# A change to a kernel

A Trainium2 kernel in raw Bass. Each change is traced through the code before it is run; then its result is given, and at the end why.

## The inputs

From the reference program:

~~~python
kernel_name = 'mk_conv_seq_d4_conv_nchw512_r2_d8dd5d'
~~~

The reference program's inputs, by name, type and shape:

~~~text
x: float32 [16, 256, 32, 32]
L0_conv_Wq: float32 [128, 256]
L0_conv_bq: float32 [128]
L0_conv_Wk: float32 [128, 256]
L0_conv_bk: float32 [128]
L0_conv_Wv: float32 [128, 256]
L0_conv_bv: float32 [128]
L0_conv_Wr: float32 [256, 128]
L0_conv_br: float32 [256]
L0_conv_gamma: float32 [256]
L0_conv_beta: float32 [256]
L0_conv_running_mean: float32 [256]
L0_conv_running_var: float32 [256]
L1_conv_gn_scale: float32 [256]
L1_conv_gn_bias: float32 [256]
L1_conv_w_qkv: float32 [768, 256]
L1_conv_b_qkv: float32 [768]
L1_conv_w_proj: float32 [256, 256]
L1_conv_b_proj: float32 [256]
L2_conv_norm1_w: float32 [256]
L2_conv_norm1_b: float32 [256]
L2_conv_kv_w: float32 [512, 256]
L2_conv_kv_b: float32 [512]
L2_conv_norm2_w: float32 [256]
L2_conv_norm2_b: float32 [256]
L2_conv_out_w: float32 [256, 256]
L2_conv_out_b: float32 [256]
L3_conv_bias: float32 [256]
L3_conv_up_filter: float32 [12]
L3_conv_down_filter: float32 [12]
~~~

## The kernel

This version passes the check below. Parts that the changes do not touch are left out, as marked.

~~~python
from contextlib import ExitStack
import concourse.bass as bass
from concourse import mybir
ALU = mybir.AluOpType
ACT = mybir.ActivationFunctionType
AX_X = mybir.AxisListType.X
F32 = mybir.dt.float32
F32R = mybir.dt.float32r
B, C, H, W = 16, 256, 32, 32
P = 128
CT = C // P
N = H * W
HALF = N // 2
NT = N // P
CR = C // 2
Q4 = 4
HEADS, DH = 8, 32
GROUPS4 = HEADS // Q4
UNITS = GROUPS4 * 2
STACK = 3 * DH
# ... lines 21 to 24 left out
REACH = 3
# ... lines 26 to 28 left out
VEC = {}
for _name, _n in (("bq", 1), ("bk", 1), ("bv", 1), ("br", CT), ("gamma", CT), ("beta", CT), ("mean", CT), ("var", CT),
                  ("gn1_scale", CT), ("gn1_bias", CT), ("b_qk", 2 * GROUPS4), ("b_proj", CT),
                  ("gn2_scale", CT), ("gn2_bias", CT), ("gn3_scale", CT), ("gn3_bias", CT)):
    VEC[_name] = (sum(n for _, n in VEC.values()), _n)
NVEC = sum(n for _, n in VEC.values())
# ... lines 35 to 45 stand in the diff
    48: ["up0", "up1"], 49: ["up2", "up3"], 50: ["up4", "up5"], 51: ["up6", "up7"],
    52: ["dn00"], 53: ["dn01"], 54: ["dn02"], 55: ["dn03"],
# ... lines 48 to 50 left out
OF_B, OF_J = ("q1", "k1", "v1"), ("l0", "corr", "soft", "av", "wr", "stats1", "norm1", "q0", "k0", "v0")
FIRST = [name for names in SIDE.values() for name in names if name.startswith(OF_J)]
def beside(n, i, j):
    for name in SIDE.get(n, ()):
        if name == "copy_x" or name.startswith(OF_B) or (i is not None and not name.startswith(OF_J)) \
                or (j is not None and name.startswith(OF_J)):
# ... lines 57 to 64 stand in the diff
def number(image):
    return image[0] + image[1] if isinstance(image, tuple) else image
def chain_kernel(nc, x, weights, vectors, rows, filters, consts, out):
    with ExitStack() as ctx:
# ... lines 69 to 76 stand in the diff
        ps = ctx.enter_context(nc.psum_tensor("ps", [P, 8, HALF], F32))
        wq0 = sb("wq0", [P, CT, 3 * CR])
# ... lines 79 to 102 left out
        gve = sb("gve", [P, 3, CT])
        rstd = sb("rstd", [P, 3, CT])
# ... lines 105 to 124 stand in the diff
            hi1 = sb("hi1", [P, 2, N], F32R, over=own)
            lo1 = sb("lo1", [P, 2, N], F32R, over=own)
# ... lines 127 to 157 left out
        def v(name, i=0):
            at = VEC[name][0]
            return vec[:, at + i:at + i + 1]
        def vv(name):
            at, n = VEC[name]
            return vec[:, at:at + n]
        def both(at=6):
# ... lines 165 to 169 left out
        prep_p = signal("prep_p", 0)
# ... lines 171 to 175 left out
        corr0 = signal("corr0", 1)
# ... lines 177 to 181 left out
        av0 = signal("av0", 1)
# ... lines 183 to 193 left out
        lo1_ok = signal("lo1_ok", 8)
        stack_ok = [signal(f"stack_ok{g}", 6 * Q4, 16) for g in range(GROUPS4)]
        v1_mm = signal("v1_mm", 2)
# ... lines 197 to 214 stand in the diff
        xn2_ok = signal("xn2_ok", 2)
        ones2 = signal("ones2", 1)
# ... lines 217 to 243 left out
        o3_ok = signal("o3_ok", 2)
        stored = signal("stored", 2, 16)
# ... lines 246 to 256 stand in the diff
            with eng.Fori(1, B - 1) as b:
                period((b, 0), (b, -1), (b, 1))
            period(B - 1, B - 2, None)
            last(B - 1)
        def copied(eng, n, *images):
            if n % 4 or not isinstance(images[0], tuple):
                return images
            register = eng.alloc_register(f"image_at_step{n}")
# ... lines 265 to 279 stand in the diff
                for ct in range(CT):
                    sp.dma_start(xb[:, ct, :], x[number(j), ct * P:(ct + 1) * P, :]).then_inc(x_in.sem, 16)
            def copy_x(b, i, j):
                if i is not None:
                    sp.wait_ge(xn2_ok.sem, xn2_ok(i, 2))
                sp.dma_start(xa[:, :, :], xb[:, :, :]).then_inc(xa_in.sem, 16)
                if j is not None:
                    sp.wait_ge(xa_in.sem, xa_in(b, 1))
                    load(j)
            def stack(b, before, g, part):
                sp.wait_ge(hi1_ok.sem, hi1_ok(b, 2 * (2 * g + part + 1)))
                sp.wait_ge(lo1_ok.sem, lo1_ok(b, 2 * (2 * g + part + 1)))
                if before is not None:
                    sp.wait_ge(s_mm.sem, s_mm(before, STEPS * Q4 // 2 * (g + 1)))
                for h in range(Q4):
                    for r, of in enumerate(((hi1, lo1, hi1), (hi1, hi1, lo1))[part]):
                        at = slice(DH * r, DH * r + DH)
                        src = of[DH * h:DH * h + DH, part, :]
                        if part:
                            sp.dma_start(ks[at, g * Q4 + h, :].bitcast(F32), src.bitcast(F32))\
                              .then_inc(stack_ok[g].sem, 16)
                        else:
                            sp.dma_start(qs[at, 2 * g:2 * g + 2, h, :].bitcast(F32),
# ... lines 303 to 309 stand in the diff
                sp.wait_ge(o3_ok.sem, o3_ok(i, ct + 1))
                sp.dma_start(out[number(i), ct * P:(ct + 1) * P, :], o3[:, ct, :]).then_inc(stored.sem, 16)
            def side(name, b, i, j):
                if name == "copy_x":
                    copy_x(b, i, j)
                elif name in ("q1", "k1"):
                    stack(b, i, 1, int(name == "k1"))
                elif name in ("q0", "k0"):
                    stack(j, b, 0, int(name == "k0"))
                elif name in ("dn03", "dn13"):
                    store(i, int(name[2]))
# ... lines 321 to 333 left out
            def last(i):
                for names in SIDE.values():
                    for name in names:
                        if not name.startswith(OF_B + OF_J) and name != "copy_x":
                            side(name, None, i, None)
            periods(sp, first, period, last)
            sp.wait_ge(stored.sem, stored(B, 0))
        @block.gpsimd
        def _(pool):
            pool.memset(minus_half[:, :], -0.5).then_inc(prep_p.sem, 1)
            pool.wait_ge(prep_p.sem, 1)
            pool.memset(ks[STACK:STACK + 1, :, :].bitcast(F32), 1.0).then_inc(prep_p.sem, 1)
# ... lines 346 to 368 stand in the diff
                        if not name.startswith(OF_B + OF_J):
                            side(name, None, i, None)
            periods(pool, first, period, last)
        @block.vector
        def _(dve):
            dve.wait_ge(consts_in.sem, 16 * len(loads))
            dve.wait_ge(prep_p.sem, PREP_P)
            done = 0
            def prepared(ins):
                nonlocal done
                done += 1
                ins.then_inc(prep_v.sem, 1)
# ... lines 381 to 384 left out
            for r in range(WIN):
                ins = dve.tensor_scalar(dn_m[:, r * W:(r + 1) * W], dn_w[:, :], dn_h[:, r:r + 1], None, ALU.mult)
# ... lines 387 to 392 left out
            dve.wait_ge(prep_v.sem, done)
            prepared(dve.tensor_tensor(add0[:, :], add0[:, :], inv0[:, :], ALU.mult))
            dve.wait_ge(prep_v.sem, done)
            dve.tensor_tensor(add0[:, :], add0[:, :], vv("beta"), ALU.add).then_inc(prep_v.sem, 1)
            assert done + 1 == PREP_V + 1, done
            dve.wait_ge(prep_v.sem, done + 1)
# ... lines 399 to 406 left out
            def stats(n, i, src, ct):
                step, last = stepper(n, i, ct)
                for half in range(2):
                    ins = dve.bn_stats(st6[:, n, ct, half, :], src[:, ct, half * HALF:(half + 1) * HALF])
# ... lines 411 to 415 left out
                for ct in range(CT):
                    ins = dve.bn_aggr(mv[:, n, ct, :], st6[:, n, ct, :, :])
# ... lines 418 to 444 left out
            def turn(j, m):
                dst, pattern = ((qT0, "p (h w) -> p h w"), (kT0, "p (h w) -> p h w"), (vT0, "p (h w) -> p w h"))[m]
                dve.wait_ge(l0_sb.sem, l0_sb(j, m + 1))
                dve.transpose(dst[:, :, :], slots0[:, m % 2, :].rearrange(pattern, h=H)).then_inc(tr0.sem, 1)
# ... lines 449 to 456 left out
            def weights0(j):
# ... lines 458 to 461 left out
                dve.reciprocal(sum0[:, :], sum0[:, :]).then_inc(sum0_ok.sem, 1)
            def result0(j):
                dve.wait_ge(sum0_ok.sem, sum0_ok(j, 2))
                dve.wait_ge(av0.sem, av0(j, 1))
                dve.tensor_tensor(y0, ps[:, 6:8, :].rearrange("p a (c n) -> p (a c) n", n=32),
                                  sum0[:, :].unsqueeze(2).to_broadcast([P, 32, 32]), ALU.mult).then_inc(y0_ok.sem, 1)
# ... lines 468 to 470 left out
            def residual0(j, ct):
                dve.wait_ge(wr_mm.sem, wr_mm(j, ct + 1))
                dve.scalar_tensor_tensor(out=xb[:, ct, :], in0=both(), scalar=inv0[:, ct:ct + 1], in1=xb[:, ct, :],
                                         op0=ALU.mult, op1=ALU.add).then_inc(res0.sem, 1)
                dve.wait_ge(res0.sem, res0(j, ct + 1))
                dve.tensor_scalar(xb[:, ct, :], xb[:, ct, :], add0[:, ct:ct + 1], None, ALU.add).then_inc(x1_ok.sem, 1)
            def low(b, g, part):
                k = 2 * g + part
                for hf in range(2):
                    at = slice(hf * HALF, (hf + 1) * HALF)
                    dve.wait_ge(hi1_ok.sem, hi1_ok(b, 2 * k + hf + 1))
                    dve.scalar_tensor_tensor(out=lo1[:, part, at], in0=ps[:, 6 + hf, :], scalar=v("b_qk", k),
                                             in1=hi1[:, part, at].bitcast(F32), op0=ALU.add, op1=ALU.subtract)\
                        .then_inc(lo1_ok.sem, 1)
            def values_in(b, g):
                dve.wait_ge(v1_mm.sem, v1_mm(b, g + 1))
                for m in range(2):
                    dve.tensor_tensor(vo[:, 4 * m:4 * m + 4, g * Q4:(g + 1) * Q4, 0:DH],
                                      ps[:, 6 + m, :].rearrange("p (s h d) -> p s h d", s=4, d=DH),
                                      rowc[:, g * P:(g + 1) * P].rearrange("p (s h d) -> p s h d", s=1, d=DH)
                                      .to_broadcast([P, 4, Q4, DH]), ALU.add).then_inc(v1_ok.sem, 1)
            def max_steps(b, m, pair):
                k = 4 * (2 * (m % 2) + pair) + m % NT // 2
# ... lines 494 to 532 stand in the diff
                dve.scalar_tensor_tensor(out=xa[:, ct, :], in0=both(), scalar=v("b_proj", ct), in1=xa[:, ct, :],
                                         op0=ALU.add, op1=ALU.add).then_inc(x2_ok.sem, 1)
            def kv_in(i, m):
                if m == 0:
                    dve.memset(v2[:, :, C:C + 1], 1.0).then_inc(ones2.sem, 1)
                for t in (2 * m, 2 * m + 1):
                    dve.wait_ge(kv_mm.sem, kv_mm(i, t + 1))
                    dve.tensor_tensor(k2[:, t, :], ps[:, 6 + t % 2, 0:C], rowc[:, C:2 * C], ALU.add).then_inc(kv_ok.sem, 1)
                    dve.tensor_tensor(v2[:, t, 0:C], ps[:, 6 + t % 2, C:2 * C], rowc[:, 2 * C:3 * C],
                                      ALU.add).then_inc(kv_ok.sem, 1)
            def k_maxima(i, b, m):
# ... lines 544 to 547 left out
                dve.tensor_reduce(cmx[:, m * P:(m + 1) * P], k2[:, :, m * P:(m + 1) * P].rearrange("p t d -> p d t"),
                                  AX_X, ALU.max).then_inc(cmx_ok.sem, 1)
            def q_maxima(m):
                at = slice(4 * m, 4 * m + 4)
                dve.tensor_reduce(rmx[:, at], k2[:, at, :], AX_X, ALU.max, negate=True).then_inc(rmx_ok.sem, 1)
# ... lines 553 to 559 left out
            def k_less_max(i, m):
                at = slice(4 * m, 4 * m + 4)
                dve.wait_ge(cmb_ok.sem, cmb_ok(i, 1))
                dve.wait_ge(qe_ok.sem, qe_ok(i, 4 * m + 4))
                dve.tensor_tensor(k2[:, at, :], k2[:, at, :], cmx[:, :].unsqueeze(1).to_broadcast([P, 4, C]),
                                  ALU.subtract).then_inc(ksub.sem, 1)
# ... lines 566 to 591 left out
            def side(name, b, i, j):
# ... lines 593 to 664 left out
            def first():
                for name in FIRST:
                    side(name, None, None, 0)
                for m in range(NT):
                    max_steps(0, m, 0)
# ... lines 670 to 676 stand in the diff
            def period(b, i, j):
# ... lines 678 to 686 stand in the diff
                        if m < STEPS:
# ... lines 688 to 702 stand in the diff
                    for name in names:
                        if not name.startswith(OF_B + OF_J):
                            side(name, None, i, None)
            periods(dve, first, period, last)
        @block.scalar
        def _(act):
            act.wait_ge(consts_in.sem, 16 * len(loads))
            act.wait_ge(prep_v.sem, PREP_V + 1)
            def exponentials(b, i, n, pair):
                for h in (2 * pair, 2 * pair + 1):
                    k = Q4 * n + h
                    if h == 0:
                        if n > 0:
# ... lines 716 to 734 stand in the diff
                    act.wait_ge(stack_ok[1].sem, stack_ok[1](b, 6 * Q4))
                if m == 2:
                    act.wait_ge(tr0.sem, tr0(j, 1))
                act.activation(slots0[:, m % 2, :], both(), ACT.Identity, bias=v(("bq", "bk", "bv")[m]))\
                    .then_inc(l0_sb.sem, 1)
            def high(b, g, part):
                k = 2 * g + part
                for hf in range(2):
# ... lines 743 to 745 left out
                    act.activation(hi1[:, part, hf * HALF:(hf + 1) * HALF], ps[:, 6 + hf, :], ACT.Identity,
                                   bias=v("b_qk", k)).then_inc(hi1_ok.sem, 1)
            def side(name, b, i, j):
                digit = int(name[-1]) if name[-1].isdigit() else None
                if name in ("l0q", "l0k", "l0v"):
                    qkv0(j, b, "qkv".index(name[2]))
                elif name == "soft1":
                    act.wait_ge(sub0.sem, sub0(j, 1))
                    act.activation(e0, e0, ACT.Exp).then_inc(exp0.sem, 1)
                elif name in ("q0", "k0"):
                    high(j, 0, int(name == "k0"))
                elif name in ("q1", "k1"):
                    high(b, 1, int(name == "k1"))
                elif name in ("qe0", "qe1"):
                    act.wait_ge(rmx_ok.sem, rmx_ok(i, digit + 1))
                    for t in range(4 * digit, 4 * digit + 4):
                        act.activation(qe[:, t, :], k2[:, t, :], ACT.Exp, bias=rmx[:, t:t + 1],
                                       accum_out=qsum[:, t:t + 1]).then_inc(qe_ok.sem, 1)
                elif name in ("kexp0", "kexp1"):
                    at = slice(4 * digit, 4 * digit + 4)
                    act.wait_ge(ksub.sem, ksub(i, digit + 1))
                    act.activation(k2[:, at, :], k2[:, at, :], ACT.Exp).then_inc(ke_ok.sem, 1)
                elif name in ("o20", "o21"):
                    act.wait_ge(o2_mm.sem, o2_mm(i, digit + 1))
                    act.activation(o2[:, digit, :], both(), ACT.Copy).then_inc(o2_ok.sem, 1)
                elif name == "gelu":
                    act.wait_ge(gn_v[2].sem, gn_v[2](i, 12))
                    for ct in range(CT):
                        act.activation(o2[:, ct, :], o2[:, ct, :], ACT.Gelu, bias=gb[:, 2, ct:ct + 1],
                                       scale=ga[:, 2, ct:ct + 1]).then_inc(g2_ok.sem, 1)
                elif name.startswith("up"):
                    f = int(name[2:])
                    act.wait_ge(up_mm.sem, up_mm(i, f + 1))
                    act.activation(up3[:, 4 * (f % 8):4 * (f % 8) + 4, :].rearrange("p s c -> p (s c)"),
                                   ps[:, 6 + f % 2, :], ACT.Relu, scale=(1.0 - SLOPE) * ROOT2).then_inc(relu_ok.sem, 1)
                elif name in ("dn03", "dn13"):
                    ct = int(name[2])
                    act.wait_ge(dn_mm.sem, dn_mm(i, ct + 1))
                    act.activation(o3[:, ct, :], both(), ACT.Copy).then_inc(o3_ok.sem, 1)
# ... lines 785 to 811 stand in the diff
                            side(name, None, i, None)
            periods(act, first, period, last)
        @block.tensor
        def _(pe):
            pe.wait_ge(consts_in.sem, 16 * len(loads))
            pe.wait_ge(prep_p.sem, PREP_P)
            pe.wait_ge(prep_v.sem, PREP_V + 1)
            def product(dst, pairs):
                for n, (lhsT, rhs) in enumerate(pairs):
                    ins = pe.matmul(dst, lhsT, rhs, start=(n == 0), stop=(n == len(pairs) - 1))
                return ins
            def both_halves(weights, src, signal):
                for hf in range(2):
                    ins = product(ps[:, 6 + hf, :], [(w, s[:, hf * HALF:(hf + 1) * HALF]) for w, s in zip(weights, src)])
                ins.then_inc(signal.sem, 1)
# ... lines 827 to 831 left out
            def logits(b, n, pair, i):
                u, s = n // NT, n % NT
                for h in (2 * pair, 2 * pair + 1):
                    k = Q4 * n + h
                    if k >= 2:
                        pe.wait_ge(p_ok.sem, p_ok(b, k - 1))
                    elif i is not None:
                        pe.wait_ge(p_ok.sem, p_ok(i, STEPS * Q4 + k - 1))
                    if s == 0 and h == 0:
                        pe.wait_ge(row_in.sem, row_in(b, u + 1))
                    pe.matmul(ps[:, k % 2, :], ks[0:STACK + 1, (u // 2) * Q4 + h, s * P:(s + 1) * P],
                              qs[0:STACK + 1, u, h, :], start=True, stop=True).then_inc(s_mm.sem, 1)
            def max_products(b, m, pair, i=None):
                u, s = m // NT, m % NT
                if m in (0, STEPS // 2) and pair == 0:
                    pe.wait_ge(stack_ok[u // 2].sem, stack_ok[u // 2](b, 6 * Q4))
# ... lines 848 to 884 stand in the diff
                ins.then_inc(av_mm.sem, 1)
            def qkv0(b, i, j, m):
                if m == 0:
# ... lines 888 to 890 left out
                    elif b is not None:
                        pe.wait_ge(v1_ok.sem, v1_ok(b, 4))
# ... lines 893 to 897 left out
            def scores0(i, j, q):
# ... lines 899 to 902 left out
                for c in range(8 * q, 8 * q + 8):
                    for r in range(Q4):
                        at = slice(32 * r, 32 * r + 32)
                        ins = pe.matmul(ps[at, 6 + c // 16, 32 * (c % 16):32 * (c % 16) + 32],
                                        qT0[at, :, c], kT0[at, :, c], start=True, stop=True)
                if q == Q4 - 1:
                    ins.then_inc(corr0.sem, 1)
            def values0(i, j, q):
# ... lines 911 to 916 left out
                for c in range(8 * q, 8 * q + 8):
                    for r in range(Q4):
                        at = slice(32 * r, 32 * r + 32)
                        ins = pe.matmul(ps[at, 6 + c // 16, 32 * (c % 16):32 * (c % 16) + 32],
                                        pT0[at, c, :], vT0[at, :, c], start=True, stop=True)
                if q == Q4 - 1:
                    ins.then_inc(av0.sem, 1)
# ... lines 924 to 931 left out
            def qk1(b, i, g, part):
# ... lines 933 to 937 left out
                elif part == 0:
                    pe.wait_ge(v1_ok.sem, v1_ok(b, 2))
                    if i is not None:
                        pe.wait_ge(o3_ok.sem, o3_ok(i, 0))
                for hf in range(2):
                    if part == 1:
                        pe.wait_ge(lo1_ok.sem, lo1_ok(b, 2 * (k - 1) + hf + 1))
                    if part == 1 and hf == 1 and g == 0 and i is not None:
                        pe.wait_ge(gn_v[2].sem, gn_v[2](i, 6))
# ... lines 947 to 954 stand in the diff
                    ins = product(ps[:, 6 + t // 4, (t % 4) * P:(t % 4 + 1) * P],
                                  [(xn1[:, kt, t * P:(t + 1) * P], wv1[:, kt, g * P:(g + 1) * P]) for kt in range(CT)])
                ins.then_inc(v1_mm.sem, 1)
# ... lines 958 to 964 stand in the diff
                else:
                    pe.wait_ge(x2_ok.sem, x2_ok(i, 1))
                both_halves([wp1[:, kt, ct * P:(ct + 1) * P] for kt in range(CT)], channel_tiles(att1), proj_mm)
# ... lines 968 to 975 left out
            def maxima_turned(i):
                pe.wait_ge(cmx_ok.sem, cmx_ok(i, CT))
                for ct in range(CT):
                    ins = pe.transpose(ps[:, 6, ct * P:(ct + 1) * P], cmx[:, ct * P:(ct + 1) * P], ident[:, :])
                ins.then_inc(cmt_mm.sem, 1)
            def maxima_spread(i):
                pe.wait_ge(cmc_ok.sem, cmc_ok(i, 1))
                for ct in range(CT):
                    ins = pe.matmul(ps[:, 7, ct * P:(ct + 1) * P], cmc[:, ct:ct + 1].to_broadcast([P, P]),
                                    ident[:, :], start=True, stop=True)
                ins.then_inc(cmb_mm.sem, 1)
# ... lines 987 to 993 left out
            def q_turned(i, j, m):
# ... lines 995 to 1000 left out
                for hf in range(2):
                    if m == 1:
                        pe.wait_ge(qc_ok.sem, qc_ok(i, 1 + hf))
                    for t in range(4):
                        ins = pe.transpose(ps[:, 6 + hf, t * P:(t + 1) * P], qe[:, 4 * hf + t, m * P:(m + 1) * P],
# ... lines 1006 to 1015 left out
            def z_product(i, j, m):
# ... lines 1017 to 1022 left out
                for s in range(2):
                    at = slice((2 * m + s) * P, (2 * m + s + 1) * P)
# ... lines 1025 to 1027 left out
                    for kt in range(CT):
                        ins = pe.matmul(ps[:, 6 + m % 2, s * C + kt * P:s * C + (kt + 1) * P], xn2[:, kt, at],
                                        ident[:, :], start=False, stop=True, skip_group_check=True)
                ins.then_inc(z_mm.sem, 1)
            def up(i, f):
# ... lines 1033 to 1039 left out
                for m in range(4):
# ... lines 1041 to 1043 left out
                    ins = product(ps[:, 6 + f % 2, m * P:(m + 1) * P],
                                  [(up_m[:, k, :], z3[:, s, ct * P:(ct + 1) * P]) for s, k in tiles])
                ins.then_inc(up_mm.sem, 1)
            def down(i, ct, part):
                if part == 0:
                    pe.wait_ge(up_ok.sem, up_ok(i, 8 * ct + 8))
                for t in range(8 * part, 8 * part + 8):
                    lo, hi = max(t - REACH, 0), min(t + REACH + 1, H)
                    for bank in range(2):
# ... lines 1053 to 1055 left out
                        at = (r - (t - REACH)) * W
                        ins = pe.matmul(ps[:, 6 + bank, (r - 16 * bank) * W:(e - 16 * bank) * W],
# ... lines 1058 to 1060 left out
                if part == 3:
                    ins.then_inc(dn_mm.sem, 1)
            def side(name, b, i, j):
# ... lines 1064 to 1078 left out
                elif name in ("q1", "k1"):
                    qk1(b, i, 1, int(name == "k1"))
                elif name == "v0":
                    v1(j, i, 0)
                elif name == "v1":
                    v1(b, i, 1)
# ... lines 1085 to 1092 stand in the diff
                        pe.wait_ge(lo1_ok.sem, lo1_ok(j, 2))
                    average(2, i, avg16)
                elif name.startswith("kv"):
                    kv(i, digit)
                elif name == "kmaxT":
                    maxima_turned(i)
                elif name == "spread":
                    maxima_spread(i)
                elif name in ("context0", "context1"):
# ... lines 1102 to 1112 left out
            def first():
                for name in FIRST:
                    side(name, None, None, 0)
                for m in range(NT):
# ... lines 1117 to 1123 stand in the diff
            def period(b, i, j):
                for n in range(STEPS):
                    b, i, j = copied(pe, n, b, i, j)
# ... lines 1127 to 1134 stand in the diff
                        elif j is not None:
                            max_products(j, m - STEPS, pair, b)
                        if pair == 0 and (n or i is not None):
                            of, before = (b, n - 1) if n else (i, STEPS - 1)
# ... lines 1139 to 1148 stand in the diff
                            side(name, None, i, None)
            periods(pe, first, period, last)
def kernel(x, **w):
    import numpy as np
    import concourse.bacc as bacc
    from concourse.bass_utils import run_bass_kernel_spmd
    def tiles(a):
        a = np.asarray(a)
        return np.ascontiguousarray(a.reshape(-1, P, a.shape[-1]).transpose(1, 0, 2))
# ... lines 1158 to 1163 left out
    arrays = {"x": np.ascontiguousarray(x.reshape(B, C, N))}
# ... lines 1165 to 1182 left out
    lane = np.arange(P)
    h4, w4 = lane // W, lane % W
    r, d, e = (i.reshape(-1) for i in np.meshgrid(np.arange(4), np.arange(-1, 2), np.arange(2), indexing="ij"))
    up = a[L3 + "up_filter"]
    arrays["up_h"] = toeplitz(up, 2 * (4 * d[None] + h4[:, None]) - (2 * r + e)[None] + 6)
    arrays["up_w"] = toeplitz(up, 2 * w4[:, None] - np.arange(UPH)[None] + 6)
    down = a[L3 + "down_filter"]
    e2, w2 = lane // UPH, lane % UPH
# ... lines 1191 to 1204 stand in the diff
    chain_kernel(nc, ap["x"], ap, ap["vectors"], ap["rows"], ap, ap, out)
    got = run_bass_kernel_spmd(nc, [{"in_" + k: t for k, t in arrays.items()}], core_ids=[0])
    return got.results[0]["out"].reshape(B, C, H, W)
~~~

## The check

Each version is built for the chip and then run in the instruction-level simulator with its race detector on. The run must end, and the outputs must be finite and agree with the reference within bounds. A version can fail by a data race, a semaphore race, a deadlock, NaN or inf, wrong values, a read of memory that it has not written, or a refusal by the build. The simulator fills memory that was never written with NaN and refuses most reads of bytes that still belong to an earlier tile.

## Change 1, to the kernel above

~~~diff
--- before.py
+++ after.py
@@ -35,11 +35,11 @@
 LEAD = 2
 STEPS = UNITS * NT
 SIDE = {
-    0: ["q1"], 1: ["k1"], 3: ["proj0"], 4: ["proj1"], 5: ["stats2a"], 6: ["stats2b", "v1"], 7: ["norm2a"],
-    8: ["norm2b", "copy_x"], 9: ["kv0"], 10: ["kv1"], 11: ["kv2"], 12: ["kv3"], 13: ["kmax0"], 14: ["kmax1"],
-    15: ["kmaxT", "rmax0"], 16: ["spread", "rmax1"], 17: ["l0q", "qe0"], 18: ["l0k", "qe1"], 19: ["l0v", "ksub0"],
-    20: ["corr0", "kexp0", "ksub1"], 21: ["corr1", "kexp1"], 22: ["corr2", "corr3", "qn"], 23: ["soft0"],
-    24: ["soft1"], 25: ["context0"], 26: ["soft2", "context1"], 27: ["av0"], 28: ["av1"], 29: ["av2", "av3"],
+    0: ["q1"], 1: ["k1"], 3: ["v1"], 5: ["proj0"], 6: ["proj1"], 7: ["stats2a"], 8: ["stats2b"], 9: ["norm2a"],
+    10: ["norm2b", "copy_x"], 11: ["kv0"], 12: ["kv1"], 13: ["kv2"], 14: ["kv3"], 15: ["kmax0"], 16: ["kmax1"],
+    17: ["kmaxT", "rmax0"], 18: ["spread", "rmax1"], 19: ["l0q", "qe0"], 20: ["l0k", "qe1"], 21: ["l0v", "ksub0"],
+    22: ["corr0", "corr1", "kexp0", "ksub1"], 23: ["corr2", "corr3", "kexp1"], 24: ["qn", "soft0"], 25: ["soft1"],
+    26: ["context0"], 27: ["soft2", "context1"], 28: ["av0", "av1"], 29: ["av2", "av3"],
     31: ["qT0"], 32: ["qT1"], 33: ["wr0"], 34: ["wr1"], 35: ["o20", "stats1a"], 36: ["o21", "stats1b"],
     37: ["norm1a", "stats3a"], 38: ["norm1b", "stats3b"], 39: ["q0"], 40: ["norm3a", "k0"], 41: ["norm3b"],
     42: ["v0", "gelu"], 44: ["z0"], 45: ["z1"], 46: ["z2"], 47: ["z3"],
@@ -57,8 +57,8 @@
             yield name
 START = 1
 class Signal:
-    def __init__(self, sem, per_image, size=1):
-        self.sem, self.per_image, self.size = sem, per_image, size
+    def __init__(self, sem, per_image, size=1, ahead=0):
+        self.sem, self.per_image, self.size, self.ahead = sem, per_image, size, ahead
     def __call__(self, image, k):
         image, away = image if isinstance(image, tuple) else (image, 0)
         return image * (self.per_image * self.size) + ((away * self.per_image + k) * self.size + START)
@@ -69,8 +69,8 @@
         def sb(name, shape, dt=F32, over=None):
             return (over or ctx).enter_context(nc.sbuf_tensor(name, shape, dt))
         looped = []
-        def signal(name, per_image, size=1):
-            made = Signal(ctx.enter_context(nc.semaphore(name)), per_image, size)
+        def signal(name, per_image, size=1, ahead=0):
+            made = Signal(ctx.enter_context(nc.semaphore(name)), per_image, size, ahead)
             if per_image:
                 looped.append(made)
             return made
@@ -105,20 +105,17 @@
         ga = sb("ga", [P, 3, CT])
         gma = sb("gma", [P, 3, CT])
         gb = sb("gb", [P, 3, CT])
-        pick = sb("pick", [8 * Q4, 4, P])
+        ones = sb("ones", [P, DH])
         spare = sb("spare", [P, 1])
         xn1 = sb("xn1", [P, CT, N])
         ks = sb("ks", [P, HEADS, N], F32R)
         qs = sb("qs", [P, UNITS, Q4, HALF], F32R)
         vo = sb("vo", [P, NT, HEADS, DH])
         mxh = sb("mxh", [P, 4 * Q4, 2])
-        sumh = sb("sumh", [P, 2, 4 * Q4, 2])
-        apart = sb("apart", [P, 4 * Q4, 2])
-        rsum = sb("rsum", [P, 4 * Q4])
         stat = sb("stat", [P, 2, 4 * Q4])
         mrow = sb("mrow", [4 * Q4, P], F32R)
-        srow = sb("srow", [8 * Q4, P])
         prob = sb("prob", [P, 2, Q4, HALF])
+        total = sb("total", [P, Q4, HALF])
         recs = sb("recs", [P, HALF])
         att1 = sb("att1", [P, GROUPS4, N])
         with ExitStack() as own:
@@ -197,18 +194,17 @@
         v1_ok = signal("v1_ok", 4)
         max_mm = signal("max_mm", STEPS * Q4)
         max_ok = signal("max_ok", STEPS * Q4)
-        sum_ok = signal("sum_ok", STEPS * Q4)
-        join_v = signal("join_v", UNITS * 2)
-        apart_ok = signal("apart_ok", UNITS)
-        rec_ok = signal("rec_ok", UNITS * 3)
+        join_v = signal("join_v", UNITS)
+        total_ok = signal("total_ok", STEPS * Q4, ahead=Q4)
+        sum_mm = signal("sum_mm", UNITS)
+        raw_ok = signal("raw_ok", UNITS)
+        rec_ok = signal("rec_ok", UNITS)
         row_mm = signal("row_mm", UNITS)
-        row_ok = signal("row_ok", UNITS * 2)
+        row_ok = signal("row_ok", UNITS)
         row_in = signal("row_in", UNITS, 16)
         s_mm = signal("s_mm", STEPS * Q4)
         p_ok = signal("p_ok", STEPS * Q4)
         av_mm = signal("av_mm", STEPS)
-        spread_mm = signal("spread_mm", UNITS)
-        spread_ok = signal("spread_ok", UNITS)
         att_ok = signal("att_ok", UNITS)
         proj_mm = signal("proj_mm", 2)
         x2_ok = signal("x2_ok", 2)
@@ -246,11 +242,11 @@
         loads = [(wq0, weights["wq0"]), (wr0, weights["wr0"]), (wqk1, weights["wqk1"]), (wv1, weights["wv1"]),
                  (wp1, weights["wp1"]), (wkv2, weights["wkv2"]), (wo2, weights["wo2"]), (vec, vectors),
                  (rowc, rows), (ident, consts["ident"]), (avg8, consts["avg8"]), (avg16, consts["avg16"]),
-                 (pick, consts["pick"]),
                  (up_h, filters["up_h"]), (up_w, filters["up_w"]), (dn_h, filters["dn_h"]), (dn_w, filters["dn_w"])]
         PREP_V = 27
-        PREP_P = 5
-        MAX_BANKS = (2, 3, 5)
+        PREP_P = 6
+        MAX_BANKS = (2, 3)
+        ROW_BANK = 5
         def periods(eng, first, period, last):
             first()
             period(0, None, 1)
@@ -265,15 +261,15 @@
             eng.reg_mov(register, images[0][0])
             copy = eng.snap(register, min_val=1, max_val=B - 2)
             return [(copy, away) for _, away in images]
-        def spread_bank(t):
-            return MAX_BANKS[(Q4 * NT * ((t + 1) % UNITS) + 2) % 3]
+        def added(n, pair):
+            return Q4 * (n + 1) + 2 * pair + 2
         def turn_at(n):
             return (n - 1) // NT + 1 if n % NT == NT - LEAD else None
         block = ctx.enter_context(nc.Block())
         @block.sync
         def _(sp):
             for made in looped:
-                sp.sem_inc(made.sem, START)
+                sp.sem_inc(made.sem, START + made.ahead)
             for dst, src in loads:
                 sp.dma_start(dst[:, 0:WIN] if dst is dn_h else dst[tuple(slice(None) for _ in dst.shape)], src).then_inc(consts_in.sem, 16)
             def load(j):
@@ -303,7 +299,7 @@
                                          src.bitcast(F32).rearrange("p (a n) -> p a n", a=2))\
                               .then_inc(stack_ok[g].sem, 16)
             def rows_in(b, u):
-                sp.wait_ge(row_ok.sem, row_ok(b, 2 * u + 1))
+                sp.wait_ge(row_ok.sem, row_ok(b, u + 1))
                 sp.dma_start(qs[STACK:STACK + 1, u % UNITS, :, :].bitcast(F32), mrow[:, :].bitcast(F32))\
                     .then_inc(row_in.sem, 16)
             def store(i, ct):
@@ -346,23 +342,35 @@
             pool.wait_ge(prep_p.sem, 2)
             pool.memset(stat[:, :, :], 1.0).then_inc(prep_p.sem, 1)
             pool.wait_ge(prep_p.sem, 3)
+            pool.memset(ones[:, :], 1.0).then_inc(prep_p.sem, 1)
+            pool.wait_ge(prep_p.sem, 4)
             pool.wait_ge(consts_in.sem, 16 * len(loads))
             pool.tensor_scalar(inv0[:, :], vv("var"), EPS, None, ALU.add).then_inc(prep_p.sem, 1)
-            pool.wait_ge(prep_p.sem, 4)
+            pool.wait_ge(prep_p.sem, 5)
             pool.tensor_tensor(inv0[:, :], inv0[:, :], minus_half[:, :], ALU.pow).then_inc(prep_p.sem, 1)
             def side(name, b, i, j):
                 if name in ("norm1a", "norm2a", "norm3a"):
                     n = int(name[4]) - 1
                     pool.wait_ge(gn_v[n].sem, gn_v[n](j if n == 0 else i, 9))
                     pool.tensor_tensor(rstd[:, n, :], gve[:, n, :], minus_half[:, :], ALU.pow).then_inc(gn_p[n].sem, 1)
+            def add(b, n, pair):
+                s, at = n % NT, slice(2 * pair, 2 * pair + 2)
+                pool.wait_ge(p_ok.sem, p_ok(b, Q4 * n + 2 * pair + 2))
+                if s > 1:
+                    pool.wait_ge(total_ok.sem, total_ok(b, Q4 * n + 2 * pair + 2))
+                pool.tensor_tensor(total[:, at, :], prob[:, 0, at, :] if s == 1 else total[:, at, :],
+                                   prob[:, n % 2, at, :], ALU.add)                    .then_inc(total_ok.sem, 6 if s == 1 and pair == 0 else 2)
             def first():
                 for name in FIRST:
                     side(name, None, None, 0)
             def period(b, i, j):
                 for n in range(STEPS):
                     b, i, j = copied(pool, n, b, i, j)
-                    for name in [*beside(2 * n, i, j), *beside(2 * n + 1, i, j)]:
-                        side(name, b, i, j)
+                    for pair in range(2):
+                        if n % NT:
+                            add(b, n, pair)
+                        for name in beside(2 * n + pair, i, j):
+                            side(name, b, i, j)
             def last(i):
                 for names in SIDE.values():
                     for name in names:
@@ -494,39 +502,24 @@
                 for e in range(2):
                     at = Q4 * m + 2 * pair + e
                     dve.wait_ge(max_mm.sem, max_mm(b, at + 1))
-                    dve.tensor_reduce(mxh[:, k, e:e + 1], ps[:, MAX_BANKS[at % 3], :], AX_X, ALU.max,
+                    dve.tensor_reduce(mxh[:, k, e:e + 1], ps[:, MAX_BANKS[at % 2], :], AX_X, ALU.max,
                                       negate=True).then_inc(max_ok.sem, 1)
             def maxima_joined(b, t):
                 dve.wait_ge(max_ok.sem, max_ok(b, Q4 * NT * (t + 1)))
                 dve.wait_ge(row_mm.sem, row_mm(b, t))
                 dve.tensor_tensor(stat[:, 0, :].bitcast(F32R), mxh[:, :, 0], mxh[:, :, 1], ALU.min).then_inc(join_v.sem, 1)
-                dve.wait_ge(join_v.sem, join_v(b, 2 * t + 1))
-                dve.tensor_tensor(apart[:, :, :], stat[:, 0, :].unsqueeze(2).to_broadcast([P, 4 * Q4, 2]), mxh[:, :, :],
-                                  ALU.subtract).then_inc(join_v.sem, 1)
-                dve.wait_ge(join_v.sem, join_v(b, 2 * t + 2))
-            def sums_joined(b, t):
-                dve.wait_ge(row_mm.sem, row_mm(b, t + 1))
-                dve.wait_ge(apart_ok.sem, apart_ok(b, t + 1))
-                dve.tensor_tensor(apart[:, :, :], apart[:, :, :], sumh[:, t % 2, :, :], ALU.mult).then_inc(rec_ok.sem, 1)
-                dve.wait_ge(rec_ok.sem, rec_ok(b, 3 * t + 1))
-                dve.tensor_tensor(rsum[:, :], apart[:, :, 0], apart[:, :, 1], ALU.add).then_inc(rec_ok.sem, 1)
-                dve.wait_ge(rec_ok.sem, rec_ok(b, 3 * t + 2))
-                dve.reciprocal(stat[:, 1, :], rsum[:, :]).then_inc(rec_ok.sem, 1)
             def rows_turned(b, t):
                 dve.wait_ge(row_mm.sem, row_mm(b, t + 1))
                 dve.wait_ge(row_in.sem, row_in(b, t))
-                dve.tensor_copy(mrow[:, :], ps[0:4 * Q4, spread_bank(t), 0:P]).then_inc(row_ok.sem, 1)
-                dve.tensor_copy(srow[:, :], ps[0:8 * Q4, spread_bank(t), 0:P]).then_inc(row_ok.sem, 1)
-            def reciprocals_in(b, u):
-                dve.wait_ge(spread_mm.sem, spread_mm(b, u + 1))
-                dve.wait_ge(att_ok.sem, att_ok(b, u))
-                dve.tensor_copy(recs[:, :], ps[:, spread_bank(u + 1), :]).then_inc(spread_ok.sem, 1)
+                dve.tensor_copy(mrow[:, :], ps[0:4 * Q4, ROW_BANK, 0:P]).then_inc(row_ok.sem, 1)
             def normalise(b, u):
                 g, th = u // 2, u % 2
-                dve.wait_ge(av_mm.sem, av_mm(b, (u + 1) * NT))
-                dve.wait_ge(spread_ok.sem, spread_ok(b, u + 1))
-                dve.tensor_tensor(att1[:, g, th * HALF:(th + 1) * HALF], ps[:, 4, :], recs[:, :],
-                                  ALU.mult).then_inc(att_ok.sem, 1)
+                at = slice(th * HALF, (th + 1) * HALF)
+                dve.wait_ge(sum_mm.sem, sum_mm(b, u + 1))
+                dve.reciprocal(recs[:, :], ps[:, ROW_BANK, :]).then_inc(rec_ok.sem, 1)
+                dve.wait_ge(rec_ok.sem, rec_ok(b, u + 1))
+                dve.wait_ge(raw_ok.sem, raw_ok(b, u + 1))
+                dve.tensor_tensor(att1[:, g, at], att1[:, g, at], recs[:, :], ALU.mult).then_inc(att_ok.sem, 1)
             def residual1(i, ct):
                 dve.wait_ge(proj_mm.sem, proj_mm(i, ct + 1))
                 dve.wait_ge(xa_in.sem, xa_in(i, 1))
@@ -670,7 +663,6 @@
                     max_steps(0, m, 1)
                 maxima_joined(0, 0)
                 rows_turned(0, 0)
-                sums_joined(0, 0)
                 for m in range(NT, NT + LEAD):
                     max_steps(0, m, 0)
                     max_steps(0, m, 1)
@@ -678,9 +670,8 @@
                 for n in range(STEPS):
                     b, i, j = copied(dve, n, b, i, j)
                     t = turn_at(n)
-                    if t is not None:
-                        if t < UNITS or j is not None:
-                            maxima_joined(b, t)
+                    if t is not None and (t < UNITS or j is not None):
+                        maxima_joined(b, t)
                         rows_turned(b, t)
                     for pair in range(2):
                         m = n + NT + LEAD
@@ -688,15 +679,12 @@
                             max_steps(b, m, pair)
                         elif j is not None:
                             max_steps(j, m - STEPS, pair)
-                        if pair == 1 and t is not None and (t < UNITS or j is not None):
-                            sums_joined(b, t)
-                        of, u = (b, n // NT - 1) if n else (i, UNITS - 1)
-                        if n % NT == 0 and pair == 0 and of is not None:
-                            normalise(of, u)
+                        if n % NT == 1 and pair == 0:
+                            of, u = (b, n // NT - 1) if n > 1 else (i, UNITS - 1)
+                            if of is not None:
+                                normalise(of, u)
                         for name in beside(2 * n + pair, i, j):
                             side(name, b, i, j)
-                        if pair == 0 and t is not None:
-                            reciprocals_in(b, t - 1)
             def last(i):
                 normalise(i, UNITS - 1)
                 for names in SIDE.values():
@@ -716,19 +704,18 @@
                             act.wait_ge(av_mm.sem, av_mm(b, n - 1))
                         elif i is not None:
                             act.wait_ge(av_mm.sem, av_mm(i, STEPS - 1))
+                    if h == 2 * pair:
+                        done = n - 1 if n % NT == 2 else n - 2
+                        if done >= 0:
+                            act.wait_ge(total_ok.sem, total_ok(b, added(done, pair)))
+                        elif i is not None:
+                            act.wait_ge(total_ok.sem, total_ok(i, added(STEPS + done, pair)))
                     act.wait_ge(s_mm.sem, s_mm(b, k + 1))
                     act.activation(prob[:, n % 2, h, :], ps[:, k % 2, :], ACT.Exp).then_inc(p_ok.sem, 1)
-            def sums(b, m, pair):
-                k = 4 * (2 * (m % 2) + pair) + m % NT // 2
-                for e in range(2):
-                    at = Q4 * m + 2 * pair + e
-                    bank = MAX_BANKS[at % 3]
-                    act.wait_ge(max_ok.sem, max_ok(b, at + 1))
-                    act.activation(ps[:, bank, :], ps[:, bank, :], ACT.Exp, bias=mxh[:, k, e:e + 1],
-                                   accum_out=sumh[:, m // NT % 2, k, e:e + 1]).then_inc(sum_ok.sem, 1)
-            def halves(b, t):
-                act.wait_ge(join_v.sem, join_v(b, 2 * t + 2))
-                act.activation(apart[:, :, :], apart[:, :, :], ACT.Exp).then_inc(apart_ok.sem, 1)
+            def unscaled(b, u):
+                g, th = u // 2, u % 2
+                act.wait_ge(av_mm.sem, av_mm(b, (u + 1) * NT))
+                act.activation(att1[:, g, th * HALF:(th + 1) * HALF], ps[:, 4, :], ACT.Copy).then_inc(raw_ok.sem, 1)
             def qkv0(j, b, m):
                 act.wait_ge(l0_mm.sem, l0_mm(j, m + 1))
                 if m == 0 and b is not None:
@@ -785,27 +772,18 @@
             def first():
                 for name in FIRST:
                     side(name, None, None, 0)
-                for m in range(NT + LEAD):
-                    sums(0, m, 0)
-                    sums(0, m, 1)
-                    if m == NT - 1:
-                        halves(0, 0)
             def period(b, i, j):
                 for n in range(STEPS):
                     b, i, j = copied(act, n, b, i, j)
                     for pair in range(2):
                         exponentials(b, i, n, pair)
-                        t = turn_at(n)
-                        if t is not None and pair == 0 and (t < UNITS or j is not None):
-                            halves(b, t)
-                        m = n + NT + LEAD
-                        if m < STEPS:
-                            sums(b, m, pair)
-                        elif j is not None:
-                            sums(j, m - STEPS, pair)
+                        of, u = (b, n // NT - 1) if n else (i, UNITS - 1)
+                        if n % NT == 0 and pair == 0 and of is not None:
+                            unscaled(of, u)
                         for name in beside(2 * n + pair, i, j):
                             side(name, b, i, j)
             def last(i):
+                unscaled(i, UNITS - 1)
                 for names in SIDE.values():
                     for name in names:
                         if not name.startswith(OF_B + OF_J):
@@ -848,37 +826,38 @@
                 head = 2 * (s % 2) + pair
                 for e in range(2):
                     k = Q4 * m + 2 * pair + e
-                    if k >= 3:
-                        pe.wait_ge(sum_ok.sem, sum_ok(b, k - 2))
+                    if k >= 2:
+                        pe.wait_ge(max_ok.sem, max_ok(b, k - 1))
                     elif i is not None:
-                        pe.wait_ge(sum_ok.sem, sum_ok(i, STEPS * Q4 - (1, 0, 2)[k]))
-                    if k % (Q4 * NT) == 2 and (u > 0 or i is not None):
-                        pe.wait_ge(spread_ok.sem, spread_ok(b, u - 1))
-                    pe.matmul(ps[:, MAX_BANKS[k % 3], :], qs[0:STACK, u, head, (s // 2) * P:(s // 2 + 1) * P],
+                        pe.wait_ge(max_ok.sem, max_ok(i, STEPS * Q4 + k - 1))
+                    pe.matmul(ps[:, MAX_BANKS[k % 2], :], qs[0:STACK, u, head, (s // 2) * P:(s // 2 + 1) * P],
                               ks[0:STACK, (u // 2) * Q4 + head, e * HALF:(e + 1) * HALF],
                               start=True, stop=True).then_inc(max_mm.sem, 1)
-            def turn(b, t, joined=True):
-                if joined:
-                    pe.wait_ge(sum_ok.sem, sum_ok(b, Q4 * NT * (t + 1)))
-                    pe.wait_ge(join_v.sem, join_v(b, 2 * t + 1))
-                else:
-                    pe.wait_ge(sum_ok.sem, sum_ok(b, Q4 * STEPS))
-                pe.wait_ge(rec_ok.sem, rec_ok(b, 3 * t))
-                pe.transpose(ps[0:8 * Q4, spread_bank(t), 0:P], stat[:, :, :].rearrange("p a k -> p (a k)"),
+            def turn(b, t, i=None):
+                pe.wait_ge(join_v.sem, join_v(b, t + 1))
+                if t >= 2:
+                    pe.wait_ge(rec_ok.sem, rec_ok(b, t - 1))
+                elif i is not None:
+                    pe.wait_ge(rec_ok.sem, rec_ok(i, UNITS + t - 1))
+                pe.transpose(ps[0:8 * Q4, ROW_BANK, 0:P], stat[:, :, :].rearrange("p a k -> p (a k)"),
                              ident[:, :]).then_inc(row_mm.sem, 1)
-            def spread(b, t):
-                pe.wait_ge(row_ok.sem, row_ok(b, 2 * t + 2))
-                for a in range(4):
-                    ins = pe.matmul(ps[:, spread_bank(t), a * P:(a + 1) * P], pick[:, a, :], srow[:, :],
+            def sums(b, u, j):
+                pe.wait_ge(total_ok.sem, total_ok(b, added(u * NT + NT - 1, 1)))
+                if u + 1 < UNITS:
+                    pe.wait_ge(row_ok.sem, row_ok(b, u + 2))
+                elif j is not None:
+                    pe.wait_ge(row_ok.sem, row_ok(j, 1))
+                for h in range(Q4):
+                    ins = pe.matmul(ps[DH * h:DH * h + DH, ROW_BANK, :], ones[:, :], total[:, h, :],
                                     start=True, stop=True)
-                ins.then_inc(spread_mm.sem, 1)
+                ins.then_inc(sum_mm.sem, 1)
             def values(b, n, i=None):
                 u, s = n // NT, n % NT
                 pe.wait_ge(p_ok.sem, p_ok(b, Q4 * n + Q4))
                 if s == 0 and n > 0:
-                    pe.wait_ge(att_ok.sem, att_ok(b, u))
+                    pe.wait_ge(raw_ok.sem, raw_ok(b, u))
                 elif n == 0 and i is not None:
-                    pe.wait_ge(att_ok.sem, att_ok(i, UNITS))
+                    pe.wait_ge(raw_ok.sem, raw_ok(i, UNITS))
                 for h in range(Q4):
                     ins = pe.matmul(ps[DH * h:DH * h + DH, 4, :], vo[:, s, (u // 2) * Q4 + h, :],
                                     prob[:, n % 2, h, :], start=(s == 0), stop=(s == NT - 1))
@@ -947,8 +926,6 @@
                     product(ps[:, 6 + hf, :], [(wqk1[:, kt, k * P:(k + 1) * P], xn1[:, kt, hf * HALF:(hf + 1) * HALF])
                                                for kt in range(CT)]).then_inc(qk1_mm.sem, 1)
             def v1(b, i, g):
-                if g == 1 and i is not None:
-                    pe.wait_ge(x2_ok.sem, x2_ok(i, 2))
                 for t in range(NT):
                     if t % 4 == 0:
                         pe.wait_ge(lo1_ok.sem, lo1_ok(b, 2 * (2 * g + 1) + t // 4 + 1))
@@ -958,7 +935,7 @@
             def proj(b, i, ct):
                 if ct == 0:
                     if b is not None:
-                        pe.wait_ge(lo1_ok.sem, lo1_ok(b, 8))
+                        pe.wait_ge(v1_ok.sem, v1_ok(b, 4))
                     else:
                         pe.wait_ge(o3_ok.sem, o3_ok(i, 0))
                     pe.wait_ge(att_ok.sem, att_ok(i, UNITS))
@@ -1085,8 +1062,7 @@
                 elif name in ("proj0", "proj1"):
                     proj(b, i, digit)
                 elif name == "norm2a":
-                    if b is not None:
-                        pe.wait_ge(v1_ok.sem, v1_ok(b, 4))
+                    pe.wait_ge(x2_ok.sem, x2_ok(i, 2))
                     average(1, i, avg16)
                 elif name == "norm3a":
                     if j is not None:
@@ -1117,7 +1093,6 @@
                     max_products(0, m, 0)
                     max_products(0, m, 1)
                 turn(0, 0)
-                pe.wait_ge(row_ok.sem, row_ok(0, 2))
                 for m in range(NT, NT + LEAD):
                     max_products(0, m, 0)
                     max_products(0, m, 1)
@@ -1127,8 +1102,10 @@
                     for pair in range(2):
                         logits(b, n, pair, i)
                         t = turn_at(n)
-                        if pair == 0 and t is not None:
-                            turn(b, t, t < UNITS or j is not None)
+                        if pair == 0 and t is not None and t < UNITS:
+                            turn(b, t, i)
+                        elif pair == 0 and t == UNITS and j is not None:
+                            turn(j, 0, b)
                         m = n + NT + LEAD
                         if m < STEPS:
                             max_products(b, m, pair)
@@ -1139,10 +1116,14 @@
                             values(of, before, i)
                         for name in beside(2 * n + pair, i, j):
                             side(name, b, i, j)
-                        if pair == 0 and t is not None:
-                            spread(b, t)
+                        if pair == 1 and n % NT == 0:
+                            if n:
+                                sums(b, n // NT - 1, j)
+                            elif i is not None:
+                                sums(i, UNITS - 1, b)
             def last(i):
                 values(i, STEPS - 1)
+                sums(i, UNITS - 1, None)
                 for names in SIDE.values():
                     for name in names:
                         if not name.startswith(OF_B + OF_J):
@@ -1191,14 +1172,10 @@
     arrays["dn_h"] = toeplitz(down, e2[:, None] - 2 * np.arange(WIN)[None] + 11)
     arrays["dn_w"] = toeplitz(down, w2[:, None] - 2 * np.arange(W)[None] + 5)
     arrays["ident"] = np.eye(P, dtype=np.float32)
-    arrays["pick"] = np.zeros((2, Q4, 4, 4, Q4, DH), np.float32)
-    for h in range(Q4):
-        for t in range(4):
-            arrays["pick"][1, h, t, t, h] = 1.0
-    arrays["pick"] = arrays["pick"].reshape(8 * Q4, 4, P)
     for name, size in (("avg8", 8), ("avg16", 16)):
         arrays[name] = np.kron(np.eye(P // size), np.full((size, size), 1.0 / size)).astype(np.float32)
-    nc = bacc.Bacc("TRN2", target_bir_lowering=False, num_devices=1)
+    nc = bacc.Bacc("TRN2", target_bir_lowering=False, num_devices=1,
+                   dynamic_dma_scratch_size=1024)
     ap = {k: nc.dram_tensor("in_" + k, t.shape, mybir.dt.from_np(t.dtype), kind="ExternalInput").ap()
           for k, t in arrays.items()}
     out = nc.dram_tensor("out", (B, C, N), F32, kind="ExternalOutput").ap()
~~~

### Trace

1. The hunks in order.
- SIDE moves `v1` to slot 3 and `proj`..`kv` two slots later, and packs `corr` and `av`.
- `Signal` gains `ahead`.
- `pick`, `sumh`, `apart`, `rsum`, `srow` go; `ones` and `total` come.
- `total_ok`, `sum_mm`, `raw_ok` are new; `join_v`, `rec_ok`, `row_ok` are recounted.
- `PREP_P` is 6, `MAX_BANKS` is (2, 3), `ROW_BANK` is 5.
- Sync starts each semaphore at `START + made.ahead`.
- Pool memsets `ones` and gets `add`.
- DVE loses the sum path; `normalise` takes a reciprocal of bank 5.
- ACT loses `sums` and `halves`, and gains `unscaled` and a `total_ok` wait.
- PE: `max_products`, `turn`, `sums`, `values` and the side waits change.
- The host drops `pick` and shrinks the DMA scratch.

2. Counts of `total_ok`. There are 128 per image and it starts at 5, that is k=4. `add(1,0)` adds 6, giving k=10, and `added(1,0)` = 8+0+2 = 10. `add(1,1)` gives 12, `add(2,0)` 14, `add(7,1)` 36. `add(9,0)` gives 42 = `added(9,0)`. A unit adds 6+2+24 = 32, four units 128. The last add of an image leaves k=132 = `added(31,1)`, and the next image sees it as k=4. The counts agree.

3. Is `prob` overwritten before Pool has read it? At n=2 `done` is 1, since `add(1)` reads both slots. At n=3 it is 1, at n=8 it is 6, at n=9 it is 7, at n=10 it is 9. At n=0 and 1 of a later image it is 30 and 31 of `i`. Each is the last Pool reader of that slot, per pair. The PE reader is covered by `av_mm(b, n - 1)`. Every waited value is reached.

4. `total`. For s>1, `add(2,0)` waits for k=10 and `add(2,1)` for 12, the earlier write of the same pair. This is needed, as the GPSIMD page in the Trainium skill says consecutive Pool instructions are no barrier between cores. Can `add(9,0)` overwrite `total` while `sums(b,0)` reads it? It waits `p_ok(b,38)`; ACT's exponential 37 waits `s_mm(b,38)`, which comes from `logits(9,0)`. That is queued behind `sums` at n=8, pair 1. The tensor engine page in the Trainium skill says matmuls start and complete in program order. Closed, and the same holds at n=1 after `sums(i,3)`.

5. Bank 5. The order is turn 1 at n=6, sums 0 at n=8, turn 2 at n=14, sums 1 at n=16, turn 3 at 22, sums 2 at 24, turn(j,0) at 30.
- `sums(b,0)` waits `row_ok(b,2)`, the copy of turn 1.
- `turn(b,2)` waits `rec_ok(b,1)`, and `turn(j,0,b)` waits `rec_ok(b,3)`, unit 2.
- `turn(b,1,i)` waits `rec_ok(i,4)`.
In the last image no turn(j,0) exists, so what orders `sums(15,3)` behind the reciprocal of unit 2? That reciprocal is on DVE at n=25, pair 0. PE's `down` waits `up_ok(i, 8 * ct + 8)` in slots 52 onward. The DVE work on `up6` and `up7` in slot 51 comes behind the reciprocal, whose completion DVE has waited for by `rec_ok`. The lines that increment `up_ok` are left out; with eight per `ct` they plausibly close it.

6. Banks 2 and 3. Product k uses bank k%2 and waits `max_ok(b,k-1)`, the read of k-2. For k=0 and 1 it waits 127 and 128 of `i`. Closed.

7. `mxh` and `stat`. The removed `join_v` wait also kept `max_steps` behind the read of `mxh`. `rows_turned` now follows at once and waits `row_mm(b,t+1)`, and PE's turn waits `join_v(b,t+1)`. Closed. `stat[:,1]` keeps 1.0 from the memset, so the transpose reads written bytes.

8. `recs` is rewritten without the old `att_ok` wait. Between two units DVE waits `max_mm` products that wait for later `max_ok`. In the last period the side chains between DVE and PE do the same. The read has finished eight steps before.

9. Bank 4 and `att1`. `unscaled(b,0)` waits `av_mm(b,8)`; `values(b,8)` waits `raw_ok(b,1)`. `values(j,0)` waits `raw_ok(b,4)`. DVE waits `raw_ok` before the product in place. Does the copy overwrite `att1` under `proj` of the earlier image? `proj` is on PE at slots 5 and 6, before `values(b,7)` at n=8. Closed. `proj` waits `att_ok(i,4)`, produced on DVE at n=1.

10. Moves in SIDE. `v1` at slot 3 waits `lo1_ok(b,7)` and 8, made at slot 1. The write of `vo` group 1 follows `v1_mm`, behind `values(i,31)` at n=0. `proj` waits `v1_ok(b,4)`, so banks 6 and 7 are free; `norm2a` waits `x2_ok(i,2)`. The per-engine order of `ksub`, `kexp`, `qn` and `soft` is the old one.

11. Deadlock. ACT at n=2 waits `add(1)`, which waits ACT at n=1. Pool's `norm2a` sits in slot 9 after `add(4,1)`; ACT at n=6 needs only `add(4)`. DVE at n=9 waits `sum_mm(b,1)`, from PE at n=8, which needs `add(7,1)` and rows of n=6. In the last image, `rows_turned(b,4)` is gone when `j` is None. Does sync still call `rows_in(b,4)` there? Its period lines are left out, so this remains open. The printed tail has `sums(i,3,None)`, `unscaled` and `normalise` in matching order.

12. Values. `total` sums `prob` over the eight key tiles; `ones` [128,32] sums over partitions into rows 32h..32h+31, the layout of bank 4. The same `prob` feeds both, so the quotient is the softmax average.

13. Build. `total` is 8192 B and `ones` 128; removed are 2048+256+128+64+512 = 3008. Growth is 5312 B, and the scratch shrinks from 16 KiB to 1 KiB, freeing about 15 KiB if the size is per partition. No visible DMA is issued from Pool. `PREP_P`: memsets 1 to 4, add 5, pow 6. Pool's operands are all in SBUF. Increments of 2 and 6 on a compute instruction stand against the overview page of the Trainium skill, which names 1 for compute; whether the builder refuses others is not shown.

14. Weighing. The riskiest new access is the rewrite of `total` at s=1, closed by `p_ok`, `s_mm` and PE order. The left-out sync period and the larger increments are the remaining risks, neither shown to fail. The forecast is a pass.

Verdict before the run: it passes the check (chance of passing: 77 in 100).

### Result

The version passed the check. It also gave the right result on a Trainium2 chip.

## Why change 1 passed

A near version failed with a data race:

~~~text
RaceCondition: Single-core race (core 0)
READ(total) without proper synchronization with prior op WRITE(total) which is Pool instruction #15, but this READ is only synchronized with Pool instructions through #14.
Prior Instruction I-507 :  PL TensorTensor wait:S[p_ok]>=11 out=[dt.float32@total_set:[[2048, 128], [1, 1024]]] in=[dt.float32@total_set:[[2048, 128], [1, 1024]], dt.float32@prob_set:[[4096, 128], [1, 1024]]] op=AluOpType.add  update:S[total_ok]++1
[cut]
~~~

From that version to this one (the hunks that bear on the fault; one other is left out):

~~~diff
--- before.py
+++ after.py
@@ -59,6 +58,6 @@
 START = 1
 class Signal:
-    def __init__(self, sem, per_image, size=1):
-        self.sem, self.per_image, self.size = sem, per_image, size
+    def __init__(self, sem, per_image, size=1, ahead=0):
+        self.sem, self.per_image, self.size, self.ahead = sem, per_image, size, ahead
     def __call__(self, image, k):
         image, away = image if isinstance(image, tuple) else (image, 0)
@@ -71,6 +70,6 @@
             return (over or ctx).enter_context(nc.sbuf_tensor(name, shape, dt))
         looped = []
-        def signal(name, per_image, size=1):
-            made = Signal(ctx.enter_context(nc.semaphore(name)), per_image, size)
+        def signal(name, per_image, size=1, ahead=0):
+            made = Signal(ctx.enter_context(nc.semaphore(name)), per_image, size, ahead)
             if per_image:
                 looped.append(made)
@@ -197,5 +196,5 @@
         max_ok = signal("max_ok", STEPS * Q4)
         join_v = signal("join_v", UNITS)
-        total_ok = signal("total_ok", ADDS)
+        total_ok = signal("total_ok", STEPS * Q4, ahead=Q4)
         sum_mm = signal("sum_mm", UNITS)
         raw_ok = signal("raw_ok", UNITS)
@@ -264,5 +263,5 @@
             return [(copy, away) for _, away in images]
         def added(n, pair):
-            return (n // NT) * 2 * (NT - 1) + 2 * (n % NT - 1) + pair + 1
+            return Q4 * (n + 1) + 2 * pair + 2
         def turn_at(n):
             return (n - 1) // NT + 1 if n % NT == NT - LEAD else None
@@ -271,5 +270,5 @@
         def _(sp):
             for made in looped:
-                sp.sem_inc(made.sem, START)
+                sp.sem_inc(made.sem, START + made.ahead)
             for dst, src in loads:
                 sp.dma_start(dst[:, 0:WIN] if dst is dn_h else dst[tuple(slice(None) for _ in dst.shape)], src).then_inc(consts_in.sem, 16)
@@ -358,6 +357,8 @@
                 s, at = n % NT, slice(2 * pair, 2 * pair + 2)
                 pool.wait_ge(p_ok.sem, p_ok(b, Q4 * n + 2 * pair + 2))
+                if s > 1:
+                    pool.wait_ge(total_ok.sem, total_ok(b, Q4 * n + 2 * pair + 2))
                 pool.tensor_tensor(total[:, at, :], prob[:, 0, at, :] if s == 1 else total[:, at, :],
-                                   prob[:, n % 2, at, :], ALU.add).then_inc(total_ok.sem, 1)
+                                   prob[:, n % 2, at, :], ALU.add)                    .then_inc(total_ok.sem, 6 if s == 1 and pair == 0 else 2)
             def first():
                 for name in FIRST:
@@ -843,8 +844,8 @@
             def sums(b, u, j):
                 pe.wait_ge(total_ok.sem, total_ok(b, added(u * NT + NT - 1, 1)))
-                if u + 2 < UNITS:
-                    pe.wait_ge(row_ok.sem, row_ok(b, u + 3))
+                if u + 1 < UNITS:
+                    pe.wait_ge(row_ok.sem, row_ok(b, u + 2))
                 elif j is not None:
-                    pe.wait_ge(row_ok.sem, row_ok(j, u + 3 - UNITS))
+                    pe.wait_ge(row_ok.sem, row_ok(j, 1))
                 for h in range(Q4):
                     ins = pe.matmul(ps[DH * h:DH * h + DH, ROW_BANK, :], ones[:, :], total[:, h, :],
~~~

The easiest place to break is Pool's running sum: for `s > 1`, `add(b, n, pair)` reads the `total` half that the previous step's add wrote. The line `pool.wait_ge(total_ok.sem, total_ok(b, Q4 * n + 2 * pair + 2))` keeps it right. `add(2,0)` brings the count to k=14, exactly what `add(3,0)` waits for; `add(2,1)` brings 16 for `add(3,1)`.

The near version has no such wait. Its message names the writer I-507 with `wait:S[p_ok]>=11`, that is k=10 plus START: `add(0, 2, 0)`, Pool #15. The reader is cut off; likely `add(0, 3, 0)`. `add(2,0)` was ordered indirectly, because ACT at n=2 waits `added(1, pair)` before raising `p_ok`. At n=3 `done` is again 1, so `p_ok` carries order only through the adds of step 1, which fits "through #14".

The rule: a Pool read of an earlier Pool write needs a semaphore path or an explicit drain; by the message, queue order was not accepted.

`ahead=Q4` and increments of 6 and 2 make the new count equal the index used in `p_ok`. Separately, near `sums(b,0)` waits `row_ok(b, 3)`, which needs PE's own later turn at n=14: likely a hang, not run. Here `row_ok(b, u + 2)` needs turn 1 at n=6.

The trace in hindsight. Step 4 decided it by matching k=10 and k=12 to the earlier write of the same pair; step 2's counts recount correctly. Step 4's reason is false as applied: "This is needed, as the GPSIMD page" rests on a page warning about partitions a different core wrote, whereas both adds cover the same 128 partitions, so the message supplies the rule. Step 14 ranked the `s == 1` rewrite highest; the near run failed at an accumulating read. Step 5's last-image order and step 11's `rows_in` rested on left-out lines, and step 8 partly on unspecified side chains. The pass on simulator and chip settles that those left-out lines serve, and that increments of 2 and 6 and the smaller scratch are accepted.

To carry over. When a sum is accumulated in place on Pool, check that each add waits on the completion of the add whose result it reads, and do not count on an indirect path through another engine that holds for the first step only.
